# A change to a kernel

A Trainium2 kernel in raw Bass. Each change is traced through the code before it is run; then its result is given, and at the end why.

## The inputs

From the reference program:

~~~python
kernel_name = 'mk_gnn_resnorm_d4_gnn_r32_359e8f'
~~~

The reference program's inputs, by name, type and shape:

~~~text
x: float32 [3125, 256]
src: int32 [50000]
dst: int32 [50000]
edge_attr_10: float32 [50000, 10]
edge_attr_128: float32 [50000, 128]
edge_attr_4: float32 [50000, 4]
edge_attr_64: float32 [50000, 64]
L0_gnn_w_00_0: float32 [64, 64]
L0_gnn_w_11_0: float32 [64, 64]
L0_gnn_w_01_1: float32 [64, 64]
L0_gnn_w_10_1: float32 [64, 64]
L0_gnn_fc_w1: float32 [10, 64]
L0_gnn_fc_w2: float32 [64, 1]
L1_gnn_betas: float32 [4]
L2_gnn_u: float32 [64, 128]
L2_gnn_W1: float32 [448, 512]
L2_gnn_b1: float32 [512]
L2_gnn_W2: float32 [512, 256]
L2_gnn_b2: float32 [256]
L3_gnn_W_edge: float32 [128, 256]
L3_gnn_b_edge: float32 [256]
L3_gnn_W1: float32 [256, 256]
L3_gnn_b1: float32 [256]
L3_gnn_W2: float32 [256, 256]
L3_gnn_b2: float32 [256]
L3_gnn_eps: float32 []
L3_gnn_gamma: float32 [256]
L3_gnn_beta: float32 [256]
~~~

## The kernel

This version passes the check below. Parts that the changes do not touch are left out, as marked.

~~~python
import math
from contextlib import ExitStack
import concourse.bass as bass
from concourse import mybir
F32 = mybir.dt.float32
F16 = mybir.dt.float16
I32 = mybir.dt.int32
ALU = mybir.AluOpType
ACT = mybir.ActivationFunctionType
AX = mybir.AxisListType
P = 128
N = 3125
E = 50000
D = 256
MUL = 64
W = -(-N // P)
NPAD = W * P
# ... lines 18 to 20 left out
RING = 10
# ... lines 22 to 27 left out
PAIR_ITERS = -(-E // (SE * UNROLL))
# ... lines 29 to 45 left out
TROWS = NPAD + P
TABLES = 6
# ... lines 48 to 54 left out
GROUPS = [(g, min(4, W - g)) for g in range(0, W, 4)]
HID = 512
class Tally:
    def __init__(self, sem, base):
        self.sem, self.n = sem, base
    def link(self, eng, ins):
        ins.then_inc(self.sem, 1)
        self.n = self.n + 1
        eng.wait_ge(self.sem, self.n)
def wait_pos(eng, sem, value):
    if not (isinstance(value, int) and value <= 0):
        eng.wait_ge(sem, value)
def window(t, w):
    return t[:, bass.ds(w, 1), :].rearrange("p w d -> p (w d)")
def for_pairs(eng, body, n=W - 1):
# ... lines 70 to 79 left out
class Program:
    def __init__(self, nc, ctx, io):
        self.nc, self.ctx, self.io = nc, ctx, io
        self.sems = []
        self.ps = ctx.enter_context(nc.psum_tensor("ps", [P, 8, 512], F32))
        self.zeroed = nc.alloc_semaphore(name="zeroed")
        self.zero_count = 16 * (W + 1 + -(-TABLES * TROWS * 65 // (P * NPAD)))
        self.kept = nc.alloc_semaphore(name="kept")
# ... lines 88 to 90 left out
        self.X = self.sb(ctx, "X", [P, W, D])
        self.iota = self.sb(ctx, "iota", [P, P])
        self.lower = self.sb(ctx, "lower", [P, P])
        self.ident = self.sb(ctx, "ident", [P, P])
        self.ident16 = self.sb(ctx, "ident16", [P, P], F16)
        self.part = self.sb(ctx, "part", [P, 1])
# ... lines 97 to 103 left out
    def sb(self, ctx, name, shape, dt=F32):
        return ctx.enter_context(self.nc.sbuf_tensor(name, shape, dt))
    def sem(self, name):
        self.sems.append(self.nc.alloc_semaphore(name=name))
        return self.sems[-1]
    def end_stage(self):
        self.nc.clear_and_free_semaphores(self.sems)
        self.sems = []
        self.nc.all_engine_barrier()
    def setup(self):
        nc, io = self.nc, self.io
        dst_in, x_in = self.sem("su_dst_in"), self.sem("su_x_in")
        consts, chain, sums, zero_ready = self.sem("su_consts"), self.sem("su_chain"), self.sem("su_sums"), self.sem("su_zero_ready")
        part_ready, xpad = self.sem("su_part"), self.sem("su_xpad")
        pchain = self.sem("su_pchain")
        with ExitStack() as ctx:
            sb = lambda name, shape, dt=F32: self.sb(ctx, name, shape, dt)
            zeros = self.zeros
            ones = sb("ones", [P, P])
# ... lines 123 to 136 left out
            waits = sb("waits", [P, 2, W])
# ... lines 138 to 146 left out
            def _(sp):
                sp.dma_start(dst_all[:, :], io["dst_t"]).then_inc(dst_in, 16)
                sp.wait_ge(xpad, 1)
                sp.dma_start(self.X[:, 0:W - 1, :],
                             io["x"][0:(W - 1) * P, :].rearrange("(w p) d -> p w d", p=P)).then_inc(x_in, 16)
                sp.dma_start(self.X[0:TAIL, W - 1, :], io["x"][(W - 1) * P:N, :]).then_inc(x_in, 16)
                sp.wait_ge(zero_ready, 1)
                for w in range(ZEROED_FIRST):
                    sp.dma_start(self.count_rows[w], zeros[:]).then_inc(self.zeroed, 16)
                sp.wait_ge(x_in, 32)
# ... lines 157 to 176 left out
            def _(dve):
# ... lines 178 to 203 left out
                for h in range(2):
                    half = kept_of[:, h * PAIR_ITERS // 2:(h + 1) * PAIR_ITERS // 2, :]
# ... lines 206 to 224 left out
                for w in range(1, W + 1):
                    if w > 1:
                        last = nc.vector.tensor_tensor(osum[:], osum[:], late[:, (w - 1) % 2, :], ALU.add)
# ... lines 228 to 237 left out
            def _(pe):
                pe.wait_ge(consts, 1)
                pe.wait_ge(part_ready, 1)
                nc.tensor.matmul(self.ps[:, 0, 0:W + 1], ones[:], below[:], start=True,
                                 stop=True).then_inc(sums, 1)
# ... lines 243 to 257 left out
    def layer0_edges(self, ACC):
        nc, io, ps = self.nc, self.io, self.ps
# ... lines 260 to 262 left out
        hid_ready, silu_ready, rad_ready = self.sem("a_hid"), self.sem("a_silu"), self.sem("a_rad")
        factors, scaled, hot = self.sem("a_factors"), self.sem("a_scaled"), self.sem("a_hot")
        summed, added = self.sem("a_summed"), self.sem("a_added")
# ... lines 266 to 269 left out
        with ExitStack() as ctx:
# ... lines 271 to 273 left out
            rows = sb("rows", [P, RING, 2, D])
            fc1, fc2 = sb("fc1", [20, P]), sb("fc2", [P, 2])
            hid = sb("hid", [P, 2, P])
# ... lines 277 to 304 left out
            def loop(eng, body):
                body(0)
                with eng.Fori(1, PAIR_ITERS - 1) as i:
                    body(i)
                for i in range(PAIR_ITERS - 1, ITERS):
                    body(i)
            @block.sync
            def _(sp):
# ... lines 313 to 320 left out
                def body(i):
                    for b in range(UNROLL):
                        s, k, _ = step(i, b)
                        if isinstance(i, int) and s in zeroing:
                            piece, zero = zeroing[s]
                            sp.dma_start(piece, zero).then_inc(self.zeroed, 16)
                        wait_pos(sp, summed, 2 * (s - RING + 1))
                        o = sp.value_load(self.off[0:1, bass.ds(s, 1)], min_val=0, max_val=EP - SE)
                        sp.dma_start(rec[:, k, :, :], io["rec"][bass.ds(o, SE), :]
                                     .rearrange("(t p) c -> p t c", t=2)).then_inc(ld[k], 16)
                        sp.dma_start(emb[:, k, :], io["emb"][:, bass.ds(o, P)]).then_inc(ld[k], 16)
                sums = io["sums"].rearrange("(p r) c -> p (r c)", p=P)
# ... lines 333 to 371 left out
                def body(i):
                    for b in range(UNROLL):
                        s = i * UNROLL + b
                        if not (isinstance(s, int) and s + LEAD >= STEPS):
                            gather(i, b + LEAD)
                        if b in SOON and not (isinstance(i, int) and i == 0):
                            scatter(i, SOON.index(b))
# ... lines 379 to 419 left out
            def _(pe):
                pe.wait_ge(once, 64)
                def hidden(i, b):
                    s, k, it = step(i, b)
                    pe.wait_ge(ld[k], 32 * (it + 1))
                    wait_pos(pe, silu_ready, s)
                    nc.tensor.matmul(ps[:, 0, 0:P], fc1[:], emb[:, k, :], start=True,
                                     stop=True).then_inc(hid_ready, 1)
# ... lines 428 to 470 left out
            def _(dve):
# ... lines 472 to 516 left out
                def compare(i, b):
# ... lines 518 to 522 left out
                    for q in range(2):
# ... lines 524 to 528 left out
                        last = nc.vector.scalar_tensor_tensor(junk[:, q, :], key_row(b % 2, 0, 2), mine,
# ... lines 530 to 603 left out
    def norm_end(self, ctx, tag, Y):
        nc = self.nc
        st = self.sb(ctx, tag + "_st", [P, W, 6])
        mv = self.sb(ctx, tag + "_mv", [P, W, 2])
        std = self.sb(ctx, tag + "_std", [P, W])
        epsc = self.sb(ctx, tag + "_eps", [P, 1])
        var_ready, std_ready = self.sem(tag + "_var"), self.sem(tag + "_stdr")
        rec_ready, written = self.sem(tag + "_rec"), self.sem(tag + "_norm")
        stats_ready = self.sem(tag + "_stats")
        def scalar_part(act):
            act.wait_ge(var_ready, 1)
            nc.scalar.activation(std[:], mv[:, :, 1], ACT.Sqrt, bias=epsc[:]).then_inc(std_ready, 1)
        def vector_begin(dve):
            nc.vector.memset(epsc[:], 1.0e-5).then_inc(rec_ready, 1)
            dve.wait_ge(rec_ready, 1)
        def vector_part(dve, summed, count):
# ... lines 620 to 633 left out
    def layer0_nodes(self, ACC):
        nc, io, ps = self.nc, self.io, self.ps
        loaded, scaled = self.sem("b_loaded"), self.sem("b_scaled")
        turned, moved, mixed, resid = self.sem("b_turned"), self.sem("b_moved"), self.sem("b_mixed"), self.sem("b_resid")
        staged, vsums = self.sem("b_staged"), self.sem("b_vsums")
        tick = self.sem("b_tick")
        scale = 1.679177 / (math.sqrt(2.0 * MUL) * math.sqrt(64.0) * math.sqrt(16.0))
        with ExitStack() as ctx:
            wgt = self.sb(ctx, "wgt", [P, 2, MUL])
            stage = self.sb(ctx, "stage", [P, 2, 512])
            vsum = self.sb(ctx, "vsum", [P, 2, MUL])
            turn = self.sb(ctx, "turn", [P, 2, 512])
            Y = self.sb(ctx, "Yb", [P, W, D])
            scalar_part, vector_begin, vector_part, _ = self.norm_end(ctx, "bn", Y)
            block = ctx.enter_context(nc.Block())
            @block.sync
            def _(sp):
                sp.dma_start(wgt[0:MUL, 0, :], io["w_00_0"]).then_inc(loaded, 16)
                sp.dma_start(wgt[MUL:P, 0, :], io["w_11_0"]).then_inc(loaded, 16)
                sp.dma_start(wgt[0:MUL, 1, :], io["w_01_1"]).then_inc(loaded, 16)
                sp.dma_start(wgt[MUL:P, 1, :], io["w_10_1"]).then_inc(loaded, 16)
            @block.gpsimd
            def _(pool):
                self.late_pairs(pool, tick, range(0, WITH_NODES))
# ... lines 658 to 678 left out
            def _(act):
                act.wait_ge(loaded, 64)
                nc.scalar.mul(wgt[MUL:P, 0, :], wgt[MUL:P, 0, :], 1.0 / math.sqrt(3.0)).then_inc(scaled, 1)
                def move(w, k):
                    act.wait_ge(turned, w + 1)
                    wait_pos(act, mixed, w - 1)
                    nc.scalar.copy(turn[:, k, :], ps[:, k, :]).then_inc(moved, 1)
                for_pairs(act, move)
                move(W - 1, 0)
                scalar_part(act)
            @block.vector
            def _(dve):
# ... lines 691 to 701 left out
                def residual(w, k):
# ... lines 703 to 706 left out
                    ins = nc.vector.scalar_tensor_tensor(
# ... lines 708 to 715 left out
    def attention(self, layer, T, HS, betas, places, ss):
        nc, ps, H = self.nc, self.ps, self.X
# ... lines 718 to 720 left out
        scaled, turned, t_high, t_low = (self.sem(n + x) for x in ("scaled", "turned", "thigh", "tlow"))
        h_high, h_low = self.sem(n + "hhigh"), self.sem(n + "hlow")
        tick = self.sem(n + "tick0")
        with ExitStack() as ctx:
# ... lines 725 to 748 left out
            def _(pool):
                if layer == 0:
                    self.late_pairs(pool, tick, range(WITH_NODES, WITH_NODES + WITH_NORMS))
                def low(w, k):
                    pool.wait_ge(h_high, w + 1)
                    nc.gpsimd.tensor_tensor(window(HS[1], w), window(H, w), window(HS[0], w),
                                            ALU.subtract).then_inc(h_low, 1)
                for_pairs(pool, low)
                low(W - 1, 0)
            @block.vector
            def _(dve):
# ... lines 760 to 769 left out
                def low(w, k):
                    dve.wait_ge(t_high, w + 1)
                    part = bass.ds(w * P, P)
# ... lines 773 to 779 left out
            def _(pe):
                def turn(w, k):
                    pe.wait_ge(scaled, w + 1)
                    wait_pos(pe, t_low, w - 1)
                    for t in range(2):
                        last = nc.tensor.transpose(ps[:, k, t * P:(t + 1) * P], hn[:, k, t * P:(t + 1) * P],
                                                   self.ident[:])
                    last.then_inc(turned, 1)
                for_pairs(pe, turn)
                turn(W - 1, 0)
# ... lines 790 to 794 left out
        totalled, landed, consts, tick = (self.sem(n + x) for x in ("totalled", "landed", "consts", "tick"))
# ... lines 796 to 798 left out
        mixed, done, chain = (self.sem(n + x) for x in ("mixed", "done", "chain"))
        with ExitStack() as ctx:
# ... lines 801 to 806 left out
            first = self.sb(ctx, n + "first", [P, TABLES, P])
# ... lines 808 to 942 left out
            def _(act):
# ... lines 944 to 955 left out
                def totals(w, k):
# ... lines 957 to 960 left out
                    nc.scalar.copy(total[:, k, :, :], totals_ps(k)).then_inc(totalled, 1)
# ... lines 962 to 979 left out
                act.wait_ge(consts, 1)
# ... lines 981 to 996 left out
            def _(pool):
                nc.gpsimd.memset(floor[:], FLOOR).then_inc(consts, 1)
                nc.gpsimd.memset(attr[:, :, :, MUL:MUL + 1], 1.0).then_inc(consts, 1)
                def scatter(w, k):
# ... lines 1001 to 1004 left out
                    if not (isinstance(w, int) and w == 0):
                        pool.wait_ge(landed, 16 * TABLES * w)
# ... lines 1007 to 1022 left out
                else:
                    for_pairs(pool, scatter)
                    scatter(W - 1, 0)
                    pool.wait_ge(landed, 16 * TABLES * W)
            @block.vector
            def _(dve):
# ... lines 1029 to 1033 left out
                def logit(w, k, ahead=False, before=True):
# ... lines 1035 to 1039 left out
                    for c in range(NSC):
# ... lines 1041 to 1044 left out
                        nc.vector.scalar_tensor_tensor(L[:, k, cols], ps[:, c % 4, 0:SC], betas[:, layer:layer + 1],
                                                       L[:, k, cols], ALU.mult, ALU.add).then_inc(logits, 1)
# ... lines 1047 to 1051 left out
                    nc.vector.tensor_scalar(neg[:, k:k + 1], mx[:, k:k + 1], -1.0, None,
                                            ALU.mult).then_inc(max_ready, 1)
                def match(w, k):
                    dve.wait_ge(attr_in, 32 * (w + 1))
                    wait_pos(dve, merged, w - 1)
                    nc.vector.tensor_tensor(same[:, k, :, :], ids[:, k, :].rearrange("p (q e) -> p q e", q=TABLES),
                                            srcf[:, bass.ds(group(w), TABLES)].unsqueeze(2)
                                            .to_broadcast([P, TABLES, P]), ALU.is_equal).then_inc(matched, 1)
                def firsts(w, k):
                    dve.wait_ge(matched, w + 1)
                    nc.vector.tensor_tensor(first[:], same[:, k, :, :],
                                            self.lower[:].unsqueeze(1).to_broadcast([P, TABLES, P]),
                                            ALU.mult).then_inc(placing, 1)
                    dve.wait_ge(placing, 3 * w + 1)
                    nc.vector.tensor_reduce(earlier[:, k, :], first[:], AX.X, ALU.add).then_inc(placing, 1)
# ... lines 1067 to 1071 left out
                def spots(w, k):
                    dve.wait_ge(placing, 3 * w + 3)
                    nc.vector.tensor_tensor(spot[:, k, :], skip[:, k, :], away[:, bass.ds(group(w), TABLES)],
                                            ALU.mult).then_inc(spotted, 1)
                def places_of(w, k):
                    dve.wait_ge(spotted, w + 1)
                    wait_pos(dve, landed, 16 * TABLES * (w - 1))
                    nc.vector.tensor_tensor(place[:, k, :], spot[:, k, :], home[:, bass.ds(group(w), TABLES)],
                                            ALU.add).then_inc(placed, 1)
                def low(w, k, part):
# ... lines 1082 to 1085 left out
                    ins = nc.vector.tensor_tensor(parts[1][:, k, cols], Ex[:, cols], parts[0][:, k, cols],
# ... lines 1087 to 1089 left out
                def invert(w, k):
# ... lines 1091 to 1093 left out
                    t.link(dve, nc.vector.scalar_tensor_tensor(rden[:, k:k + 1], mx[:, k:k + 1], 0.1 * NO_EDGE,
                                                               rden[:, k:k + 1], ALU.is_gt, ALU.mult))
                def finish(w, k):
                    dve.wait_ge(mixed, w + 1)
                    nc.vector.tensor_scalar(window(H, at(w)), ps[:, 6 + k, 0:D], rden[:, k:k + 1], 0.0, ALU.mult,
# ... lines 1099 to 1117 left out
                if layer == 0:
                    dve.wait_ge(self.kept, 16)
                run(dve, window_part, W - 3)
                window_part(W - 3, 0, ahead=False)
                for part in range(LOWS):
                    low(W - 1, 0, part)
# ... lines 1124 to 1127 left out
    def prepare_attention(self, betas, places):
        nc, io = self.nc, self.io
        srcf, spare, home, away = places
        loaded, scaled, consts, homes = (self.sem("p_" + x) for x in ("in", "scaled", "consts", "homes"))
        with ExitStack() as ctx:
            base = self.sb(ctx, "p_base", [P, TABLES])
            dump = self.sb(ctx, "p_dump", [P, TABLES])
            src_i = self.sb(ctx, "p_src", [P, SUM_TILES], I32)
            block = ctx.enter_context(nc.Block())
            def by_table(t):
                return t[:].rearrange("p (g q) -> p g q", q=TABLES)
            @block.sync
            def _(sp):
                sp.dma_start(betas[:], io["betas"].to_broadcast([P, 4])).then_inc(loaded, 16)
                sp.dma_start(src_i[:], io["src_s"]).then_inc(loaded, 16)
                sp.dma_start(io["x_kept"].rearrange("(w p) d -> p w d", p=P), self.X[:]).then_inc(self.kept, 16)
            @block.gpsimd
            def _(pool):
                nc.gpsimd.iota(base[:], [[TROWS, TABLES]], base=0, channel_multiplier=0,
                               allow_small_or_imprecise_dtypes=True)
                nc.gpsimd.iota(dump[:], [[TROWS, TABLES]], base=NPAD, channel_multiplier=1,
                               allow_small_or_imprecise_dtypes=True).then_inc(consts, 1)
            @block.vector
            def _(dve):
                dve.wait_ge(loaded, 32)
                dve.wait_ge(consts, 1)
                nc.vector.tensor_scalar(betas[:], betas[:], 1.0 / (SN * SN), None, ALU.mult)
                nc.vector.tensor_copy(srcf[:], src_i[:]).then_inc(scaled, 1)
                dve.wait_ge(scaled, 1)
                nc.vector.tensor_scalar(spare[:], srcf[:], float(N), None, ALU.is_ge)
                every = lambda t: t[:].unsqueeze(1).to_broadcast([P, SUM_TILES // TABLES, TABLES])
# ... lines 1159 to 1197 stand in the diff
            W1a = sb("W1a", [MUL, HID])
            W1u = sb("W1u", [P, HID])
            W2 = sb("W2", [P, KH, D])
# ... lines 1201 to 1335 stand in the diff
        xg = [self.sem(f"h_rows_in{k}") for k in range(RING)]
        once, biased, stored, zeroed = (self.sem("h_" + x) for x in ("once", "biased", "stored", "zeroed"))
        edge_ready, pre_ready, msg_ready, hot = (self.sem("h_" + x) for x in ("edge", "pre", "msg", "hot"))
        summed, added, locals_ready, tick = (self.sem("h_" + x) for x in ("summed", "added", "locals", "tick"))
        with ExitStack() as ctx:
            sb = lambda name, shape, dt=F32: self.sb(ctx, name, shape, dt)
            We = sb("We", [P, D])
            be = sb("be", [P, D])
            XB = sb("XB", [P, W, D])
            sd = sb("h_sd", [P, RING, 2, 2], I32)
            attr = sb("h_attr", [P, RING, SE])
            rows = sb("h_rows", [P, RING, 2, D])
            pre = sb("h_pre", [P, 2, 2, D])
            msg = sb("h_msg", [P, 2, 2, D])
            dl = sb("h_dl", [P, 2, 2])
            oh = sb("h_oh", [P, 4, P])
            block = ctx.enter_context(nc.Block())
            def step(i, b):
                return i * UNROLL + b, b % RING, i * TURNS + b // RING
            def loop(eng, body):
                body(0)
                with eng.Fori(1, ITERS - 1) as i:
                    body(i)
                body(ITERS - 1)
            @block.sync
            def _(sp):
                sp.dma_start(We[:], io["W_edge"]).then_inc(once, 16)
                sp.dma_start(be[:], io["b_edge"].to_broadcast([P, D])).then_inc(once, 16)
# ... lines 1364 to 1367 left out
                def body(i):
                    for b in range(UNROLL):
                        s, k, _ = step(i, b)
                        wait_pos(sp, summed, s - RING + 1)
                        o = sp.value_load(self.off[0:1, bass.ds(s, 1)], min_val=0, max_val=EP - SE)
                        sp.dma_start(sd[:, k, :, :], io["sd"][bass.ds(o, SE), :]
                                     .rearrange("(p t) c -> p t c", t=2)).then_inc(ld[k], 16)
                        sp.dma_start(attr[:, k, :], io["attr128"][:, bass.ds(o, SE)]).then_inc(ld[k], 16)
                loop(sp, body)
            @block.gpsimd
            def _(pool):
                pool.wait_ge(stored, 16 * (W // 5))
                pool.sem_inc(tick, 1)
                def body(i):
                    for b in range(UNROLL):
                        _, k, it = step(i, b)
                        pool.wait_ge(ld[k], 32 * (it + 1))
                        pool.sem_inc(tick, 1)
                        for q in range(2):
                            pool.indirect_dma_start(
                                out=rows[:, k, q, :], out_offset=None, in_=io["rows3"],
                                in_offset=bass.IndirectOffsetOnAxis(ap=sd[:, k, q, 0:1], axis=0)).then_inc(xg[k], 16)
                loop(pool, body)
            @block.tensor
            def _(pe):
# ... lines 1393 to 1402 left out
                def body(i):
                    for b in range(UNROLL):
# ... lines 1405 to 1409 left out
                        wait_pos(pe, added, s - 1)
# ... lines 1411 to 1413 left out
                        last.then_inc(summed, 1)
# ... lines 1415 to 1417 left out
            def _(act):
                def body(i):
                    for b in range(UNROLL):
                        s = i * UNROLL + b
                        act.wait_ge(pre_ready, s + 1)
                        wait_pos(act, summed, s - 1)
                        nc.scalar.activation(msg[:, b % 2, :, :], pre[:, b % 2, :, :],
                                             ACT.Relu).then_inc(msg_ready, 1)
                loop(act, body)
            @block.vector
            def _(dve):
# ... lines 1429 to 1433 left out
                def local(i, b):
                    s, k, it = step(i, b)
                    dve.wait_ge(ld[k], 32 * (it + 1))
                    nc.vector.tensor_tensor(dl[:, b % 2, :], sd[:, k, :, 1],
                                            self.win_col[:, bass.ds(s, 1)].to_broadcast([P, 2]),
                                            ALU.subtract).then_inc(locals_ready, 1)
                def add(s, p):
                    w = dve.value_load(self.win[0:1, bass.ds(s, 1)], min_val=0, max_val=W - 1)
                    dve.wait_ge(summed, s + 1)
                    wait_pos(dve, added, s)
                    a = window(AGG, w)
                    nc.vector.tensor_tensor(a, a, ps[:, 2 + p, 0:D], ALU.add).then_inc(added, 1)
# ... lines 1446 to 1466 left out
    def layer3_nodes(self, AGG):
        nc, io, ps = self.nc, self.io, self.ps
        loaded, eps1, h_ready, turned, moved = (self.sem("i_" + x) for x in ("loaded", "eps1", "h", "turned", "moved"))
        z1, r1, z2, r2 = (self.sem("i_" + x) for x in ("z1", "r1", "z2", "r2"))
        chain, bvar, bstd, coef, act_done, back, resid = (self.sem("i_" + x) for x in (
# ... lines 1472 to 1474 left out
        with ExitStack() as ctx:
# ... lines 1476 to 1480 left out
            stage = sb("i_stage", [P, 4 * D])
# ... lines 1482 to 1489 left out
            Y = sb("Yi", [P, W, D])
            scalar_part, vector_begin, vector_part, written = self.norm_end(ctx, "last", Y)
            block = ctx.enter_context(nc.Block())
            def loop(eng, body):
                body(0, 4)
                with eng.Fori(1, W // 4) as i:
                    body(i, 4)
                body(W // 4, W % 4)
            @block.sync
            def _(sp):
                for name, tile in (("V1", V1), ("V2", V2)):
                    sp.dma_start(tile[:], io[name].rearrange("(t p) n -> p t n", p=P)).then_inc(loaded, 16)
                for name, tile in (("c1", c1), ("c2", c2), ("gamma", gamma), ("beta", beta)):
                    sp.dma_start(tile[:], io[name]).then_inc(loaded, 16)
                sp.dma_start(eps[:], io["eps"].to_broadcast([P, 1])).then_inc(loaded, 16)
                for w in range(0, W, 5):
                    sp.wait_ge(written, w + 5)
                    full = min(w + 5, W - 1)
                    sp.dma_start(io["out"][w * P:full * P, :].rearrange("(w p) d -> p w d", p=P),
                                 self.X[:, w:full, :]).then_inc(stored, 16)
                sp.dma_start(io["out"][(W - 1) * P:N, :], self.X[0:TAIL, W - 1, :]).then_inc(stored, 16)
                sp.wait_ge(stored, 16 * (W // 5 + 1))
            @block.vector
            def _(dve):
                vector_begin(dve)
                dve.wait_ge(loaded, 112)
# ... lines 1516 to 1518 left out
                def update(i, m):
                    wait_pos(dve, turned, 2 * i)
                    group = lambda x: x[:, bass.ds(i * 4, m), :].rearrange("p w d -> p (w d)")
                    nc.vector.scalar_tensor_tensor(stage[:, 0:m * D], group(self.X), eps[:], group(AGG),
                                                   ALU.mult, ALU.add).then_inc(h_ready, 1)
# ... lines 1524 to 1537 left out
                nc.vector.tensor_tensor(shf[:], beta[:], shf[:], ALU.subtract).then_inc(coef, 1)
                def residual(w, k):
                    dve.wait_ge(back, w + 1)
                    nc.vector.tensor_tensor(window(Y, w), ps[:, k, 0:D], window(self.X, w), ALU.add).then_inc(resid, 1)
# ... lines 1542 to 1545 left out
            def _(pe):
                pe.wait_ge(loaded, 112)
                def body(i, m):
                    n = m * P
                    pe.wait_ge(h_ready, i + 1)
                    for t in range(2):
# ... lines 1552 to 1554 left out
                        last.then_inc(turned, 1)
                    pe.wait_ge(moved, 2 * i + 2)
# ... lines 1557 to 1570 left out
                loop(pe, body)
                def turn(w, k):
                    pe.wait_ge(act_done, 2 * w + 2)
                    wait_pos(pe, resid, w - 1)
                    for h in range(2):
                        last = nc.tensor.transpose(ps[:, k, h * P:(h + 1) * P], zr[:, k, h, :], self.ident[:])
# ... lines 1577 to 1580 left out
            def _(act):
                act.wait_ge(loaded, 112)
                def body(i, m):
                    n = m * P
                    wait_pos(act, z1, 2 * i)
                    for t in range(2):
                        act.wait_ge(turned, 2 * i + t + 1)
                        nc.scalar.copy(hT[:, t, 0:n], ps[:, t, 0:n]).then_inc(moved, 1)
                    wait_pos(act, z2, 2 * i)
                    for h in range(2):
                        act.wait_ge(z1, 2 * i + h + 1)
                        nc.scalar.activation(gT[:, h, 0:n], ps[:, 2 + h, 0:n], ACT.Relu,
                                             bias=c1[:, h:h + 1]).then_inc(r1, 1)
                    for h in range(2):
                        act.wait_ge(z2, 2 * i + h + 1)
                        nc.scalar.activation(Z[:, h, bass.ds(i * 512, n)], ps[:, 4 + h, 0:n], ACT.Identity,
                                             bias=c2[:, h:h + 1]).then_inc(r2, 1)
                loop(act, body)
                act.wait_ge(bvar, 1)
                act.wait_ge(bn_eps, 1)
                nc.scalar.activation(bsd[:], bmv[:, :, 1], ACT.Sqrt, bias=beps[:]).then_inc(bstd, 1)
                act.wait_ge(coef, 1)
                def relu(w, k):
                    wait_pos(act, back, w - 1)
                    for h in range(2):
                        nc.scalar.activation(zr[:, k, h, :], Z[:, h, bass.ds(w * P, P)], ACT.Relu,
                                             bias=shf[:, h:h + 1], scale=mul[:, h:h + 1]).then_inc(act_done, 1)
                for_pairs(act, relu)
                relu(W - 1, 0)
                scalar_part(act)
def gnn_stack(nc, io):
    with ExitStack() as ctx:
        prog = Program(nc, ctx, io)
        with ExitStack() as inner:
            prog.zeros = prog.sb(inner, "zeros", [P, NPAD])
            prog.setup()
            prog.end_stage()
            ACC = prog.sb(inner, "ACC", [P, W * ACW])
            prog.layer0_edges(ACC)
            prog.end_stage()
            prog.layer0_nodes(ACC)
            prog.end_stage()
        with ExitStack() as inner:
            T = [prog.sb(inner, f"T{x}", [P, 2, NPAD], F16) for x in ("hi", "lo")]
            HS = [prog.sb(inner, f"H{x}", [P, W, D], F16) for x in ("hi", "lo")]
            betas = prog.sb(inner, "betas", [P, 4])
            squares = prog.sb(inner, "squares", [P, W])
            places = [prog.sb(inner, "p_" + x, [P, SUM_TILES]) for x in ("srcf", "spare", "home", "away")]
            prog.prepare_attention(betas, places)
            prog.end_stage()
# ... lines 1631 to 1638 stand in the diff
            AGG = prog.sb(inner, "AGG", [P, W, D])
            prog.layer3_edges(AGG)
            prog.end_stage()
            prog.layer3_nodes(AGG)
def kernel(**inputs):
    import numpy as np
    import concourse.bacc as bacc
    from concourse.bass_utils import run_bass_kernel_spmd
    nc = bacc.Bacc("TRN2", target_bir_lowering=False, num_devices=1)
    a = {name: np.asarray(value) for name, value in inputs.items()}
    src, dst = a["src"], a["dst"]
    spare = SUM_TILES * P - E
    src_in = np.concatenate([src, np.zeros(spare, src.dtype)])
    src_id = np.concatenate([src, np.full(spare, PAD_ID, src.dtype)])
    dst_id = np.concatenate([dst, np.full(spare, PAD_ID, dst.dtype)])
    rows = lambda v: np.concatenate([v, np.zeros((spare, v.shape[1]), v.dtype)])
    emb = rows(a["edge_attr_10"]).T
    arrays = {
        "x": a["x"],
        "x_blocks": np.concatenate([a["x"][:, :MUL]] + [a["x"][:, MUL + m::3] for m in range(3)], axis=1),
        "sd": np.stack([src_in, dst_id], axis=1),
        "rec": np.concatenate([src_in[:, None], dst_id[:, None],
                               rows(a["edge_attr_4"]).view(np.int32)], axis=1)[:EP],
# ... lines 1662 to 1666 left out
        "attr64": rows(a["edge_attr_64"]),
        "attr128": rows(a["edge_attr_128"]).T,
# ... lines 1669 to 1672 left out
        "u": a["L2_gnn_u"], "W1": a["L2_gnn_W1"], "b1": a["L2_gnn_b1"].reshape(4, P).T,
        "W2": a["L2_gnn_W2"], "b2": a["L2_gnn_b2"].reshape(1, D),
# ... lines 1675 to 1681 left out
    io = {name[3:]: nc.dram_tensor(name, v.shape, mybir.dt.from_np(v.dtype), kind="ExternalInput").ap()
          for name, v in arrays.items()}
    io["counts"] = nc.dram_tensor("counts", (CARRIED + NPAD, 1), F32, kind="Internal").ap()
    io["sums"] = nc.dram_tensor("sums", (TABLES * TROWS, 65), F32, kind="Internal").ap()
    io["x_kept"] = nc.dram_tensor("x_kept", (NPAD, D), F32, kind="Internal").ap()
# ... lines 1687 to 1691 left out
~~~

## The check

Each version is built for the chip and then run in the instruction-level simulator with its race detector on. The run must end, and the outputs must be finite and agree with the reference within bounds. A version can fail by a data race, a semaphore race, a deadlock, NaN or inf, wrong values, a read of memory that it has not written, or a refusal by the build. The simulator fills memory that was never written with NaN and refuses most reads of bytes that still belong to an earlier tile. The race detector takes semaphore waits and drains, with what follows from them, as order. Queue order serves between TensorE's matmuls and transposes, except in the row-tile case below; on another engine it does not order a compute instruction's write after an earlier compute instruction's read, whatever the distance. It also counts as data races, when nothing orders them, two engines on one PSUM bank and 32-partition quadrant, reads included; two matmuls from different row tiles of one tiling mode into one bank and quadrant; and two Pool instructions in which different Q7 cores both read or both write the same 16 partitions, the cores being counted from each operand's start partition. A wait on an engine's compute instruction covers its earlier compute instructions. Most reads of SBUF or PSUM bytes last written under another tensor's name are refused, padding included.

## Change 1, to the kernel above

~~~diff
--- before.py
+++ after.py
@@ -1159,39 +1159,21 @@
                 nc.vector.tensor_tensor(by_table(home), by_table(srcf), every(base), ALU.add).then_inc(homes, 1)
                 dve.wait_ge(homes, 1)
                 nc.vector.tensor_tensor(by_table(away), every(dump), by_table(home), ALU.subtract)
-    def add_norm(self):
-        nc = self.nc
-        summed = self.sem("e_summed")
-        loaded = [self.sem(f"e_loaded{k}") for k in range(W // 5)]
-        with ExitStack() as ctx:
-            Y = self.sb(ctx, "e_Y", [P, W, D])
-            scalar_part, vector_begin, vector_part, _ = self.norm_end(ctx, "e", Y)
-            block = ctx.enter_context(nc.Block())
-            @block.sync
-            def _(sp):
-                for k in range(W // 5):
-                    sp.dma_start(Y[:, 5 * k:5 * k + 5, :], self.io["x_kept"][5 * k * P:(5 * k + 5) * P, :]
-                                 .rearrange("(w p) d -> p w d", p=P)).then_inc(loaded[k], 16)
-            @block.scalar
-            def _(act):
-                scalar_part(act)
-            @block.vector
-            def _(dve):
-                vector_begin(dve)
-                for k in range(W // 5):
-                    dve.wait_ge(loaded[k], 16)
-                    five = slice(5 * k, 5 * k + 5)
-                    nc.vector.tensor_tensor(Y[:, five, :], self.X[:, five, :], Y[:, five, :],
-                                            ALU.add).then_inc(summed, 1)
-                vector_part(dve, summed, W // 5)
     def layer2_nodes(self):
         nc, io, ps = self.nc, self.io, self.ps
         C = MUL + 1
         KH = HID // P
-        loaded, u_ready, bias_sum, bias_ready = (self.sem("g_" + x) for x in ("loaded", "u", "bsum", "bias"))
-        tab_in, mean_ready, turned, moved = (self.sem("g_" + x) for x in ("tab", "mean", "turned", "moved"))
-        hid_ready, hid_moved, o_ready, resid, chain, consts, staged = (self.sem("g_" + x) for x in (
-            "hid", "hmoved", "o", "resid", "chain", "consts", "staged"))
+        kept_in = [self.sem(f"g_kept_in{g}") for g in range(len(GROUPS))]
+        tab_in = [self.sem(f"g_tab_in{g}") for g in range(len(GROUPS))]
+        first_in, loaded, w2_in, b2_in, bias_sum, bias_ready = (self.sem("g_" + x) for x in (
+            "first", "loaded", "w2", "b2", "bsum", "bias"))
+        added, in_stats, in_var, in_std, in_inv, x_ready = (self.sem("g_" + x) for x in (
+            "added", "istats", "ivar", "istd", "iinv", "xready"))
+        mean_ready, turned, moved, hid_ready, hid_moved = (self.sem("g_" + x) for x in (
+            "mean", "turned", "moved", "hid", "hmoved"))
+        with_b2, o_ready, resid, out_stats, out_var, out_std, out_inv = (self.sem("g_" + x) for x in (
+            "withb2", "o", "resid", "ostats", "ovar", "ostd", "oinv"))
+        chain, consts = self.sem("g_chain"), self.sem("g_consts")
         with ExitStack() as ctx:
             sb = lambda name, shape, dt=F32: self.sb(ctx, name, shape, dt)
             W1x = sb("W1x", [P, 2, HID])
@@ -1201,135 +1183,221 @@
             ucol = sb("ucol", [P, 1])
             b1 = sb("b1", [P, KH])
             bias = sb("bias", [P, KH])
-            b2 = sb("b2", [1, D])
-            ones = sb("g_ones", [1, P])
-            tabs = sb("tabs", [P, 4, TABLES, C])
+            b2 = sb("b2", [P, D])
+            epsc = sb("g_eps", [P, 1])
+            tabs = sb("tabs", [P, W, TABLES, C])
             pair = sb("g_pair", [P, 4, 3, C])
             summ = sb("g_sum", [P, 4, C])
             inv = sb("g_inv", [P, 4])
             mean = sb("g_mean", [P, 4, P])
-            stage = sb("g_stage", [P, 4, D])
             xT = sb("xT", [P, 3, 4 * P])
             hid = sb("g_hidT", [P, KH, 4 * P])
             Y = sb("Yg", [P, W, D])
-            scalar_part, vector_begin, vector_part, _ = self.norm_end(ctx, "gn", Y)
+            st, mv, std = sb("g_st", [P, 2, W, 6]), sb("g_mv", [P, 2, W, 2]), sb("g_std", [P, 2, W])
             sums = io["sums"].rearrange("(t r) c -> t r c", t=TABLES)
             block = ctx.enter_context(nc.Block())
-            def loop(eng, body):
-                body(0, 4)
-                with eng.Fori(1, W // 4) as i:
-                    body(i, 4)
-                body(W // 4, W % 4)
+            last_group = len(GROUPS) - 1
             @block.sync
             def _(sp):
+                def kept(g):
+                    w, m = GROUPS[g]
+                    sp.dma_start(Y[:, w:w + m, :], io["x_kept"][w * P:(w + m) * P, :]
+                                 .rearrange("(w p) d -> p w d", p=P)).then_inc(kept_in[g], 16)
+                def tables(g):
+                    w, m = GROUPS[g]
+                    for x in range(w, w + m):
+                        sp.dma_start(tabs[:, x, :, :], sums[:, x * P:(x + 1) * P, :]
+                                     .rearrange("t p c -> p t c")).then_inc(tab_in[g], 16)
+                kept(0)
+                kept(1)
+                sp.dma_start(W1u[:], io["W1"][D + MUL:D + MUL + P, :]).then_inc(first_in, 16)
+                sp.dma_start(ucol[:], io["u"][0:1, :].rearrange("o p -> p o"),
+                             allow_slow_non_contiguous=True).then_inc(first_in, 16)
+                sp.dma_start(b1[:], io["b1"]).then_inc(first_in, 16)
+                tables(0)
                 sp.dma_start(W1x[:], io["W1"][0:D, :].rearrange("(t p) n -> p t n", p=P)).then_inc(loaded, 16)
                 sp.dma_start(W1a[:], io["W1"][D:D + MUL, :]).then_inc(loaded, 16)
-                sp.dma_start(W1u[:], io["W1"][D + MUL:D + MUL + P, :]).then_inc(loaded, 16)
-                sp.dma_start(W2[:], io["W2"].rearrange("(t p) n -> p t n", p=P)).then_inc(loaded, 16)
-                sp.dma_start(ucol[:], io["u"][0:1, :].rearrange("o p -> p o"),
-                             allow_slow_non_contiguous=True).then_inc(loaded, 16)
-                sp.dma_start(b1[:], io["b1"]).then_inc(loaded, 16)
-                sp.dma_start(b2[:], io["b2"]).then_inc(loaded, 16)
-                def body(i, m):
-                    wait_pos(sp, mean_ready, i)
-                    for w in range(m):
-                        sp.dma_start(tabs[:, w, :, :],
-                                     sums[:, bass.ds((i * 4 + w) * P, P), :].rearrange("t p c -> p t c")
-                                     ).then_inc(tab_in, 16)
-                loop(sp, body)
+                sp.dma_start(b2[:], io["b2"].to_broadcast([P, D])).then_inc(b2_in, 16)
+                sp.dma_start(W2[:], io["W2"].rearrange("(t p) n -> p t n", p=P)).then_inc(w2_in, 16)
+                for g in range(1, len(GROUPS)):
+                    if g > 1:
+                        kept(g)
+                    tables(g)
             @block.gpsimd
             def _(pool):
-                def body(i, m):
-                    wait_pos(pool, turned, 3 * i)
-                    nc.gpsimd.tensor_copy(stage[:, 0:m, :], self.X[:, bass.ds(i * 4, m), :]).then_inc(staged, 1)
-                loop(pool, body)
+                def add_kept(g):
+                    w, m = GROUPS[g]
+                    pool.wait_ge(kept_in[g], 16)
+                    nc.gpsimd.tensor_tensor(self.X[:, w:w + m, :], self.X[:, w:w + m, :], Y[:, w:w + m, :],
+                                            ALU.add).then_inc(added, 1)
+                def add_b2(g):
+                    w, m = GROUPS[g]
+                    pool.wait_ge(x_ready, g + 1)
+                    nc.gpsimd.tensor_tensor(Y[:, w:w + m, :], self.X[:, w:w + m, :],
+                                            b2[:].unsqueeze(1).to_broadcast([P, m, D]),
+                                            ALU.add).then_inc(with_b2, 1)
+                add_kept(0)
+                add_kept(1)
+                pool.wait_ge(b2_in, 16)
+                for g in range(len(GROUPS)):
+                    add_b2(g)
+                    if g + 2 < len(GROUPS):
+                        add_kept(g + 2)
             @block.vector
             def _(dve):
-                vector_begin(dve)
-                nc.vector.memset(mean[:], 0.0)
-                nc.vector.memset(ones[:], 1.0).then_inc(consts, 1)
-                dve.wait_ge(consts, 1)
-                dve.wait_ge(loaded, 112)
-                dve.wait_ge(bias_sum, 1)
-                nc.vector.tensor_tensor(bias[:], ps[:, 7, 0:KH], b1[:], ALU.add).then_inc(bias_ready, 1)
-                def means(t, i, m):
-                    dve.wait_ge(tab_in, 64 * i + 16 * m)
-                    t.link(dve, nc.vector.tensor_tensor(pair[:, 0:m], tabs[:, 0:m, 0:3, :], tabs[:, 0:m, 3:6, :],
-                                                        ALU.add))
+                nc.vector.memset(epsc[:], 1.0e-5).then_inc(consts, 1)
+                nc.vector.memset(mean[:], 0.0).then_inc(consts, 1)
+                dve.wait_ge(consts, 2)
+                t = Tally(chain, 0)
+                def statistics(side, g, source, stats_ready, var_ready):
+                    w, m = GROUPS[g]
+                    for x in range(w, w + m):
+                        last = nc.vector.bn_stats(st[:, side, x, :], source[:, x, :])
+                    last.then_inc(stats_ready, 1)
+                    dve.wait_ge(stats_ready, g + 1)
+                    for x in range(w, w + m):
+                        last = nc.vector.bn_aggr(mv[:, side, x, :], st[:, side, x, :])
+                    last.then_inc(var_ready, 1)
+                def apply(side, g, source, std_ready, inv_ready):
+                    w, m = GROUPS[g]
+                    dve.wait_ge(std_ready, g + 1)
+                    nc.vector.reciprocal(std[:, side, w:w + m], std[:, side, w:w + m]).then_inc(inv_ready, 1)
+                    dve.wait_ge(inv_ready, g + 1)
+                    for x in range(w, w + m):
+                        last = nc.vector.tensor_scalar(self.X[:, x, :], source[:, x, :], mv[:, side, x, 0:1],
+                                                       std[:, side, x:x + 1], ALU.subtract, ALU.mult)
+                    return last
+                def enter(g):
+                    dve.wait_ge(added, g + 1)
+                    statistics(0, g, self.X, in_stats, in_var)
+                def entered(g):
+                    apply(0, g, self.X, in_std, in_inv).then_inc(x_ready, 1)
+                def means(g):
+                    w, m = GROUPS[g]
+                    dve.wait_ge(tab_in[g], 16 * m)
+                    tab = tabs[:, w:w + m]
+                    t.link(dve, nc.vector.tensor_tensor(pair[:, 0:m], tab[:, :, 0:3, :], tab[:, :, 3:6, :], ALU.add))
                     t.link(dve, nc.vector.tensor_tensor(summ[:, 0:m], pair[:, 0:m, 0, :], pair[:, 0:m, 1, :],
                                                         ALU.add))
                     t.link(dve, nc.vector.tensor_tensor(summ[:, 0:m], summ[:, 0:m], pair[:, 0:m, 2, :], ALU.add))
                     t.link(dve, nc.vector.tensor_scalar(inv[:, 0:m], summ[:, 0:m, MUL], 1.0, None, ALU.max))
                     t.link(dve, nc.vector.reciprocal(inv[:, 0:m], inv[:, 0:m]))
-                    wait_pos(dve, moved, 3 * i)
-                    for w in range(m):
-                        last = nc.vector.tensor_scalar(mean[:, w, 0:MUL], summ[:, w, 0:MUL], inv[:, w:w + 1], None,
+                    wait_pos(dve, turned, 3 * g)
+                    for x in range(m):
+                        last = nc.vector.tensor_scalar(mean[:, x, 0:MUL], summ[:, x, 0:MUL], inv[:, x:x + 1], None,
                                                        ALU.mult)
                     last.then_inc(mean_ready, 1)
-                def body(i, m):
-                    t = Tally(chain, i * 5)
-                    means(t, i, m)
-                    for w in range(m):
-                        dve.wait_ge(o_ready, 4 * i + w + 1)
-                        y = window(Y, 4 * i + w)
-                        nc.vector.tensor_tensor(y, ps[:, 5 + w % 2, 0:D], window(self.X, 4 * i + w),
+                def residuals(g):
+                    w, m = GROUPS[g]
+                    dve.wait_ge(with_b2, g + 1)
+                    for x in range(w, w + m):
+                        dve.wait_ge(o_ready, x + 1)
+                        nc.vector.tensor_tensor(Y[:, x, :], ps[:, 5 + x % 2, 0:D], Y[:, x, :],
                                                 ALU.add).then_inc(resid, 1)
-                loop(dve, body)
-                vector_part(dve, resid, W)
+                    dve.wait_ge(resid, w + m)
+                    statistics(1, g, Y, out_stats, out_var)
+                enter(0)
+                means(0)
+                entered(0)
+                dve.wait_ge(first_in, 48)
+                dve.wait_ge(bias_sum, 1)
+                nc.vector.tensor_tensor(bias[:], ps[:, 7, 0:KH], b1[:], ALU.add).then_inc(bias_ready, 1)
+                for g in range(len(GROUPS)):
+                    if g < last_group:
+                        enter(g + 1)
+                        means(g + 1)
+                        entered(g + 1)
+                    if g:
+                        apply(1, g - 1, Y, out_std, out_inv)
+                    residuals(g)
+                apply(1, last_group, Y, out_std, out_inv)
             @block.tensor
             def _(pe):
-                pe.wait_ge(loaded, 112)
-                pe.wait_ge(consts, 1)
-                for t in range(KH):
-                    last = nc.tensor.matmul(ps[:, 7, t:t + 1], W1u[:, t * P:(t + 1) * P], ucol[:], start=True,
+                pe.wait_ge(first_in, 48)
+                for h in range(KH):
+                    last = nc.tensor.matmul(ps[:, 7, h:h + 1], W1u[:, h * P:(h + 1) * P], ucol[:], start=True,
                                             stop=True)
                 last.then_inc(bias_sum, 1)
-                def body(i, m):
-                    n = m * P
-                    pe.wait_ge(staged, i + 1)
-                    for t in range(2):
-                        for w in range(m):
-                            last = nc.tensor.transpose(ps[:, t, w * P:(w + 1) * P],
-                                                       stage[:, w, t * P:(t + 1) * P], self.ident[:])
+                def turns(g):
+                    w, m = GROUPS[g]
+                    pe.wait_ge(x_ready, g + 1)
+                    wait_pos(pe, moved, 3 * g)
+                    for half in range(2):
+                        for x in range(m):
+                            last = nc.tensor.transpose(ps[:, half, x * P:(x + 1) * P],
+                                                       self.X[:, w + x, half * P:(half + 1) * P], self.ident[:])
                         last.then_inc(turned, 1)
-                    pe.wait_ge(mean_ready, i + 1)
-                    for w in range(m):
-                        last = nc.tensor.transpose(ps[:, 2, w * P:(w + 1) * P], mean[:, w, :], self.ident[:])
+                    pe.wait_ge(mean_ready, g + 1)
+                    for x in range(m):
+                        last = nc.tensor.transpose(ps[:, 2, x * P:(x + 1) * P], mean[:, x, :], self.ident[:])
                     last.then_inc(turned, 1)
-                    pe.wait_ge(moved, 3 * i + 3)
+                def hidden(g):
+                    n = GROUPS[g][1] * P
+                    pe.wait_ge(moved, 3 * g + 3)
                     for h in range(KH):
                         if h >= 2:
-                            pe.wait_ge(hid_moved, KH * i + h - 1)
+                            pe.wait_ge(hid_moved, KH * g + h - 1)
                         cols = slice(h * P, (h + 1) * P)
                         out = ps[:, 3 + h % 2, 0:n]
                         nc.tensor.matmul(out, W1x[:, 0, cols], xT[:, 0, 0:n], start=True, stop=False)
                         nc.tensor.matmul(out, W1x[:, 1, cols], xT[:, 1, 0:n], start=False, stop=False)
                         nc.tensor.matmul(out, W1a[:, cols], xT[0:MUL, 2, 0:n], start=False,
                                          stop=True).then_inc(hid_ready, 1)
-                    pe.wait_ge(hid_moved, KH * (i + 1))
-                    for w in range(m):
-                        wait_pos(pe, resid, 4 * i + w - 1)
-                        out = ps[:, 5 + w % 2, 0:D]
+                def outputs(g):
+                    w, m = GROUPS[g]
+                    pe.wait_ge(hid_moved, KH * (g + 1))
+                    for x in range(m):
+                        wait_pos(pe, resid, w + x - 1)
+                        out = ps[:, 5 + (w + x) % 2, 0:D]
                         for h in range(KH):
-                            nc.tensor.matmul(out, hid[:, h, w * P:(w + 1) * P], W2[:, h, :], start=h == 0, stop=False)
-                        nc.tensor.matmul(out, ones[:], b2[:], start=False, stop=True).then_inc(o_ready, 1)
-                loop(pe, body)
+                            last = nc.tensor.matmul(out, hid[:, h, x * P:(x + 1) * P], W2[:, h, :], start=h == 0,
+                                                    stop=h == KH - 1)
+                        last.then_inc(o_ready, 1)
+                turns(0)
+                pe.wait_ge(loaded, 32)
+                hidden(0)
+                pe.wait_ge(w2_in, 16)
+                for g in range(len(GROUPS)):
+                    if g < last_group:
+                        turns(g + 1)
+                    outputs(g)
+                    if g < last_group:
+                        hidden(g + 1)
             @block.scalar
             def _(act):
+                def root(side, g, var_ready, std_ready):
+                    w, m = GROUPS[g]
+                    act.wait_ge(var_ready, g + 1)
+                    nc.scalar.activation(std[:, side, w:w + m], mv[:, side, w:w + m, 1], ACT.Sqrt,
+                                         bias=epsc[:]).then_inc(std_ready, 1)
+                def move(g):
+                    n = GROUPS[g][1] * P
+                    wait_pos(act, hid_ready, KH * g)
+                    for part in range(3):
+                        rows = P if part < 2 else MUL
+                        act.wait_ge(turned, 3 * g + part + 1)
+                        nc.scalar.copy(xT[0:rows, part, 0:n], ps[0:rows, part, 0:n]).then_inc(moved, 1)
+                def relu(g, h):
+                    w, m = GROUPS[g]
+                    wait_pos(act, o_ready, w)
+                    act.wait_ge(hid_ready, KH * g + h + 1)
+                    nc.scalar.activation(hid[:, h, 0:m * P], ps[:, 3 + h % 2, 0:m * P], ACT.Relu,
+                                         bias=bias[:, h:h + 1]).then_inc(hid_moved, 1)
+                act.wait_ge(consts, 1)
+                root(0, 0, in_var, in_std)
+                move(0)
                 act.wait_ge(bias_ready, 1)
-                def body(i, m):
-                    n = m * P
-                    wait_pos(act, o_ready, 4 * i)
-                    for t in range(3):
-                        rows = P if t < 2 else MUL
-                        act.wait_ge(turned, 3 * i + t + 1)
-                        nc.scalar.copy(xT[0:rows, t, 0:n], ps[0:rows, t, 0:n]).then_inc(moved, 1)
-                    for h in range(KH):
-                        act.wait_ge(hid_ready, KH * i + h + 1)
-                        nc.scalar.activation(hid[:, h, 0:n], ps[:, 3 + h % 2, 0:n], ACT.Relu,
-                                             bias=bias[:, h:h + 1]).then_inc(hid_moved, 1)
-                loop(act, body)
-                scalar_part(act)
+                for g in range(len(GROUPS)):
+                    relu(g, 0)
+                    if g < last_group:
+                        root(0, g + 1, in_var, in_std)
+                    if g:
+                        root(1, g - 1, out_var, out_std)
+                    for h in range(1, KH):
+                        relu(g, h)
+                    if g < last_group:
+                        move(g + 1)
+                root(1, last_group, out_var, out_std)
     def layer3_edges(self, AGG):
         nc, io, ps = self.nc, self.io, self.ps
         ld = [self.sem(f"h_edges_in{k}") for k in range(RING)]
@@ -1631,8 +1699,6 @@
             for layer in range(4):
                 prog.attention(layer, T, HS, betas, places, squares)
                 prog.end_stage()
-        prog.add_norm()
-        prog.end_stage()
         prog.layer2_nodes()
         prog.end_stage()
         with ExitStack() as inner:
~~~

### Trace

1. Hunks in order.
 - `add_norm` is removed, with its `e_` semaphores, `Y` and `norm_end` use.
 - `layer2_nodes` gets new semaphores: `kept_in` and `tab_in` per group, plus 26 single ones.
 - Buffers: `b2` becomes [P, D], `tabs` covers all W, and `stage`, `ones` and the `norm_end` tiles go. `st`, `mv` and `std` gain two sides, and `epsc` is new.
 - SP issues all loads with no waits. Pool adds `x_kept` and `b2`. DVE runs two norms, the means and the residuals.
 - PE reads `self.X` directly and loses the `ones`/`b2` matmul. ACT interleaves roots, moves and relus.
 - Banks: 0-2 turns, 3-4 hidden, 5-6 outputs, 7 bias.
 - The main program drops the `add_norm` call and its `end_stage`.

2. Sizes. W = 25, so `GROUPS` is (0,4), (4,4) … (20,4), (24,1): seven groups, `last_group` 6. `tabs` is 25·6·65·4 = 39000 bytes. With X and Y at 25600 each and the weights near 12 KiB, the visible stage is near 125 KB per partition, far from 208 KiB. Attention's `T` and `HS` are already closed. The tuples unpack 6, 6, 5, 7 and 2 names against as many strings.

3. Did `add_norm` carry an order that is now lost? `x_kept` is written by a DMA on `self.kept`. Attention layer 0 has `dve.wait_ge(self.kept, 16)`, and `end_stage` barriers follow. So `kept(g)` reads landed rows, all 3200 of them including padding. `sums` lands under `pool.wait_ge(landed, 16 * TABLES * W)` in one printed branch; the other branch is left out.

4. SP counts. `first_in` receives three DMAs and is waited at 48. `loaded` receives two, waited at 32. `w2_in` and `b2_in` have one each, waited at 16. `tab_in[g]` receives m, waited at `16 * m`: 64 for groups 0-5, 16 for group 6. Every wait asks for the full total, so the Trainium skill's warning about partial DMA counts does not bite.

5. Pool and Y. Does `add_b2(g)` overwrite Y while `add_kept(g)` may still read it? Pool order alone would not settle that. `add_kept` increments `added`; DVE waits `added, g + 1` before `enter(g)`, and `x_ready` comes later. `add_b2` waits `x_ready, g + 1`, so the chain closes it. All operands start at partition 0, so each core stays on its own 16 partitions. No Pool operand is in PSUM, and `b2` is read after `b2_in`.

6. DVE entry norm. `bn_stats` reads X, then the wait on `stats_ready` orders both `bn_aggr` and the later in-place write of X. ACT waits `in_var`, takes the root into `std`, and DVE waits `in_std`. The in-place reciprocal is followed by a wait on `in_inv` before `tensor_scalar` uses it. `st`, `mv` and `std` slices are disjoint per side and group. `act.wait_ge(consts, 1)` is met by the `epsc` memset, the first of two increments on one strict-FIFO engine, so `epsc` is written.

7. `means`. `inv`, `summ` and `pair` are single-buffered. Does `means(1)` overwrite `summ` or `inv` while the `mean` writes of `means(0)` read them? Between the two stands `entered(0)`: its reciprocal is issued after those reads, and DVE waits `inv_ready, 1`. A wait on that instruction covers earlier ones, and the same holds for every g. `pair` is protected by `t.link`. `mean` is rewritten after `wait_pos(dve, turned, 3 * g)`: for g = 1 that is 3, the third transpose block of group 0. Columns 64-127 stay zero from the memset, ordered by `consts, 2`.

8. PE banks 0-2. `turns(g)` waits `moved, 3 * g`, so ACT has copied all three banks of g−1. ACT reads bank `part` only at `turned, 3 * g + part + 1`. For g = 0: bank 0 at 1, bank 1 at 2, bank 2 at 3. PE is then in a different bank.

9. Banks 3-4. In `hidden(g)`, h = 2 waits `hid_moved` 4g+1, which frees bank 3; h = 3 waits 4g+2. For h = 0 and 1, the intervening `outputs(g-1)` has waited `hid_moved, 4g`, so both banks are read out.

10. Banks 5-6. Output index y waits `resid, y - 1`, so residual y−2, on the same bank, is done. At y = 24 the wait is 23. DVE reads at `o_ready, x + 1`. Each chain has start only at h = 0 and stop at h = 3, one group open per bank. Bank 7 holds four one-shot columns, read after `bias_sum`.

11. SBUF on ACT. `move(g)` overwrites `xT` after `hid_ready, 4g`: `hidden(g-1)` finished. `relu(g, h)` overwrites `hid` after `o_ready, w` with w = 4g: all outputs of g−1 done. `xT[0:MUL, 2]` is the only part of that slice read by the `W1a` matmul.

12. Exit norm. `apply(1, g-1)` writes X of group g−1. Readers are PE `turns(g-1)` and Pool `add_b2(g-1)`. DVE has passed `with_b2, g` and the group's `o_ready` waits in `residuals(g-1)`, both later than those reads. Y is read after `resid, w + m`. A residual takes one PSUM and one SBUF input, so the Trainium skill's limit of one PSUM tensor input for VectorE holds.

13. Deadlock at the start. DVE `enter(0)` needs `added` 1; `means(0)` needs `tab_in[0]`; `entered(0)` needs `root(0, 0)`, ACT's first work. `bias` follows. PE `turns(0)` and two hidden matmuls proceed, then wait `hid_moved` 1 from `relu(0, 0)`, which needs `bias_ready`. `root(0, 1)` needs `enter(1)`, needing `added` 2 and nothing later. The prologue drains.

14. Middle, g = 1. DVE `enter(2)` needs `added` 3, behind `add_b2(0)`, which needs `x_ready` 1 and `b2_in`. `means(2)` needs `turned` 6 from `turns(1)`. `entered(2)` needs `root(0, 2)`, after `relu(1, 0)`, which needs `o_ready` 4 and `hid_ready` 5. Output 3 needs `resid` 2 from `residuals(0)`, already issued. `hidden(1)` needs `moved` 6 from `move(1)`. `root(1, 0)` needs `out_var` 1, set at the end of `residuals(0)`. `apply(1, 0)` then runs. PE `turns(2)` needs `x_ready` 3, from `entered(2)`, while `hidden(1)` stalls only for `relu(1, 1)`, behind roots whose inputs exist. No ring.

15. End, g = 6. No `enter`. `relu(6, 0)` needs `o_ready` 24; `root(1, 5)` follows; DVE `apply(1, 5)` then `residuals(6)` up to `o_ready` 25; `root(1, 6)` needs `out_var` 7; the last `apply` ends. All DMA sems have been waited before the clear, and the last X write precedes the stage barrier.

16. Values. X = norm(attention + kept), then Y = X + b2 + output, then X = norm(Y). The `norm_end` bodies are left out in part, but eps 1.0e-5 and Sqrt on `mv[..., 1]` agree. `bn_stats` takes 256 elements into 6, and padding rows stay finite.

17. Weighing. No fault was found. The riskiest new access is the overwrite of X by `apply(1, g-1)`, closed by the waits for `with_b2, g` and `o_ready` in `residuals(g-1)`; next is the reuse of `inv`, closed by `dve.wait_ge(inv_ready, g + 1)`. The forecast is a pass.

Verdict before the run: it passes the check (chance of passing: 91 in 100).

### Result

The version passed the check. It also gave the right result on a Trainium2 chip.

## Why change 1 passed

A near version failed with a semaphore race:

~~~text
SemaphoreRace: PE (I-22938) waits for semaphore $118 g_loaded >= 80, which can be met by SP (I-22474) (incremented it to 16), SP (I-22475) (incremented it to 32), SP (I-22476) (incremented it to 48), SP (I-22481) (incremented it to 64), SP (I-22482) (incremented it to 80) and also by SP (I-22475) (incremented it to 32), SP (I-22476) (incremented it to 48), SP (I-22481) (incremented it to 64), SP (I-22482) (incremented it to 80), SP (I-22484) (incremented it to 96): on hardware the wait may pass after either.
~~~

From that version to this one:

~~~diff
--- before.py
+++ after.py
@@ -1166,5 +1166,6 @@
         kept_in = [self.sem(f"g_kept_in{g}") for g in range(len(GROUPS))]
         tab_in = [self.sem(f"g_tab_in{g}") for g in range(len(GROUPS))]
-        loaded, b2_in, u_ready, bias_sum, bias_ready = (self.sem("g_" + x) for x in ("loaded", "b2", "u", "bsum", "bias"))
+        first_in, loaded, w2_in, b2_in, bias_sum, bias_ready = (self.sem("g_" + x) for x in (
+            "first", "loaded", "w2", "b2", "bsum", "bias"))
         added, in_stats, in_var, in_std, in_inv, x_ready = (self.sem("g_" + x) for x in (
             "added", "istats", "ivar", "istd", "iinv", "xready"))
@@ -1210,13 +1211,13 @@
                 kept(0)
                 kept(1)
-                sp.dma_start(W1u[:], io["W1"][D + MUL:D + MUL + P, :]).then_inc(loaded, 16)
+                sp.dma_start(W1u[:], io["W1"][D + MUL:D + MUL + P, :]).then_inc(first_in, 16)
                 sp.dma_start(ucol[:], io["u"][0:1, :].rearrange("o p -> p o"),
-                             allow_slow_non_contiguous=True).then_inc(loaded, 16)
-                sp.dma_start(b1[:], io["b1"]).then_inc(loaded, 16)
+                             allow_slow_non_contiguous=True).then_inc(first_in, 16)
+                sp.dma_start(b1[:], io["b1"]).then_inc(first_in, 16)
                 tables(0)
                 sp.dma_start(W1x[:], io["W1"][0:D, :].rearrange("(t p) n -> p t n", p=P)).then_inc(loaded, 16)
                 sp.dma_start(W1a[:], io["W1"][D:D + MUL, :]).then_inc(loaded, 16)
                 sp.dma_start(b2[:], io["b2"].to_broadcast([P, D])).then_inc(b2_in, 16)
-                sp.dma_start(W2[:], io["W2"].rearrange("(t p) n -> p t n", p=P)).then_inc(loaded, 16)
+                sp.dma_start(W2[:], io["W2"].rearrange("(t p) n -> p t n", p=P)).then_inc(w2_in, 16)
                 for g in range(1, len(GROUPS)):
                     if g > 1:
@@ -1299,5 +1300,5 @@
                 means(0)
                 entered(0)
-                dve.wait_ge(loaded, 80)
+                dve.wait_ge(first_in, 48)
                 dve.wait_ge(bias_sum, 1)
                 nc.vector.tensor_tensor(bias[:], ps[:, 7, 0:KH], b1[:], ALU.add).then_inc(bias_ready, 1)
@@ -1313,5 +1314,5 @@
             @block.tensor
             def _(pe):
-                pe.wait_ge(loaded, 80)
+                pe.wait_ge(first_in, 48)
                 for h in range(KH):
                     last = nc.tensor.matmul(ps[:, 7, h:h + 1], W1u[:, h * P:(h + 1) * P], ucol[:], start=True,
@@ -1354,5 +1355,7 @@
                         last.then_inc(o_ready, 1)
                 turns(0)
+                pe.wait_ge(loaded, 32)
                 hidden(0)
+                pe.wait_ge(w2_in, 16)
                 for g in range(len(GROUPS)):
                     if g < last_group:
~~~

The place that could most easily break is the weight loading, because SP now issues every load without a wait and the consumers want different subsets. The kernel splits them: `first_in` gets the three DMAs for `W1u`, `ucol` and `b1` and is waited at 48; `loaded` gets `W1x` and `W1a`, waited at 32; `w2_in` and `b2_in` get one each, waited at 16. Each wait asks for its semaphore's whole total, so no other set of increments can meet it.

The near version put six DMAs on `loaded`, total 96, while PE waited for 80. The message says that wait can be met by the increments up to 80, or by a set that leaves out the first listed instruction and includes the one that reaches 96. So 80 did not prove that one particular set had landed. That `W2`'s DMA is the one reaching 96 is likely, being last in issue order. The Trainium skill says DMA completion is not FIFO per issuing engine, and that increments from another DMA in flight can fill a count. The message gives the checker's rule; the skill gives its ground on the chip. No run shown here produced stale weights; the checker refused the near version for the wait alone. The later `pe.wait_ge(loaded, 32)` and `pe.wait_ge(w2_in, 16)` then cover the first uses of the remaining weights.

The trace in hindsight. The forecast was right. Step 4 decided it: 48, 32, 16, 16 and `16 * m` (64 for groups 0-5, 16 for group 6) all recount as full totals.

Step 1's "26 single ones" recounts: the single names are 6, 6, 5, 7 and 2. Two wordings are wrong without touching the verdict. Step 13's "two hidden matmuls" are two chains of three matmuls each, six in all, before PE waits for `hid_moved` 1. Step 14's "`hidden(1)` stalls only for `relu(1, 1)`" leaves out its h = 2 wait for `hid_moved` 5, which `relu(1, 0)` meets; that relu needs only `o_ready` 4 and `hid_ready` 5, so there is still no ring.

Step 2's "near 12 KiB" stands: `W1x` 4096, `W1a` 2048, `W1u` 2048 and `W2` 4096 bytes give exactly 12 KiB.

Steps 3 and 16 rested partly on left-out lines; the pass settles both for the simulator, and the stated chip run gave the right result.

To carry over. When several DMAs share a semaphore and a consumer needs only some of them, check that each wait asks for the semaphore's full total, or that every increment it does not count is ordered after the wait or after the increments it counts, or that each subset has its own semaphore.
